# A change to a kernel

A Trainium2 kernel in raw Bass. Each change is traced through the code before it is run; then its result is given, and at the end why.

## The inputs

From the reference program:

~~~python
kernel_name = 'mk_decoder_preln_d4_seqx_r8_71f38a'
~~~

The reference program's inputs, by name, type and shape:

~~~text
x: float32 [32, 64, 128]
ctx_1024: float32 [32, 64, 128]
fside_BxS2_0: float32 [32, 64]
mask_BxS2_ff1: float32 [32, 64]
L0_attn_W: float32 [128, 384]
L0_attn_b: float32 [384]
L0_xattn_ig_kernel: float32 [384, 4]
L0_xattn_ig_bias: float32 [4]
L0_xattn_fg_kernel: float32 [384, 4]
L0_xattn_fg_bias: float32 [4]
L0_xattn_outnorm_weight: float32 [4, 32]
L0_ffn_clip_x: float32 [1]
L0_ffn_clip_down: float32 [1]
L0_ffn_w_gate: float32 [352, 128]
L0_ffn_w_up: float32 [352, 128]
L0_ffn_w_down: float32 [128, 352]
L1_attn_Wq: float32 [128, 128]
L1_attn_bq: float32 [128]
L1_attn_Wk: float32 [128, 128]
L1_attn_bk: float32 [128]
L1_attn_Wv: float32 [128, 128]
L1_attn_bv: float32 [128]
L1_attn_Wo: float32 [128, 128]
L1_attn_bo: float32 [128]
L1_attn_gamma: float32 [16]
L1_xattn_Wq: float32 [128, 128]
L1_xattn_Wk: float32 [128, 32]
L1_xattn_Wv: float32 [128, 32]
L1_xattn_Wo: float32 [128, 128]
L1_xattn_time_bias_weight: float32 []
L1_ffn_ln1_w: float32 [128]
L1_ffn_ln1_b: float32 [128]
L1_ffn_ln2_w: float32 [128]
L1_ffn_ln2_b: float32 [128]
L1_ffn_conv_w: float32 [128, 1, 3]
L1_ffn_attn_w: float32 [128, 384]
L1_ffn_proj_w: float32 [128, 128]
L1_ffn_router_w: float32 [128, 4]
L1_ffn_expert_wv: float32 [4, 128, 1024]
L1_ffn_expert_proj: float32 [4, 512, 128]
L2_attn_W_qkv: float32 [128, 384]
L2_xattn_W: float32 [128, 256]
L2_xattn_b: float32 [128]
L2_ffn_centroids: float32 [8, 128]
L2_ffn_W1: float32 [8, 128, 512]
L2_ffn_b1: float32 [8, 512]
L2_ffn_W2: float32 [8, 512, 128]
L2_ffn_b2: float32 [8, 128]
L3_attn_W_in: float32 [3072, 128]
L3_attn_b_in: float32 [3072]
L3_attn_W_out: float32 [128, 1024]
L3_attn_b_out: float32 [128]
L3_xattn_W_v: float32 [128, 128]
L3_xattn_b_v: float32 [128]
L3_xattn_W_k: float32 [128, 128]
L3_xattn_b_k: float32 [128]
L3_xattn_W_q: float32 [128, 128]
L3_xattn_b_q: float32 [128]
L3_xattn_W_o: float32 [128, 128]
L3_xattn_b_o: float32 [128]
L3_ffn_gate_w: float32 [64, 128]
L3_ffn_gate_b: float32 [64]
L3_ffn_expert_w: float32 [64, 128, 128]
L3_ffn_expert_b: float32 [64, 128]
~~~

## The kernel

This version passes the check below. Parts that the changes do not touch are left out, as marked.

~~~python
from contextlib import ExitStack
from itertools import zip_longest
import numpy as np
import concourse.bass as bass
from concourse import mybir
from concourse.alu_op_type import AluOpType as ALU
ACT = mybir.ActivationFunctionType
F32 = mybir.dt.float32
BF16 = mybir.dt.bfloat16
I32 = mybir.dt.int32
AX = mybir.AxisListType.X
RMAX = bass.bass_isa.ReduceOp.max
NSEQ, SEQ, D = 32, 64, 128
A_GROUPS = 2
HALVES = 2
P = 128
TILES = NSEQ * SEQ // P
# ... lines 18 to 22 left out
BPG = 2 * TPG
TOK = TPG * P
T2, B2, N2 = TPG // HALVES, BPG // HALVES, TOK // HALVES
# ... lines 26 to 36 left out
CONSTS = [("ident", 128), ("bd_causal", 128), ("causal", 64), ("tri01", 64), ("tri_bd", 128),
          ("blockones", 128), ("ones", 128), ("eye64", 64), ("headmask", 4), ("cos8", 8), ("sin8", 8),
          ("cosF", 64), ("sinF", 64), ("cosFq", 64), ("sinFq", 64), ("pos", 1), ("desc", 64),
          ("before", 128), ("row", 1), ("rowgroup", 4), ("rowgroup_q", 4)]
W_A = [("w0_qkv", 384), ("w0_gates", 24), ("fside", 16), ("mask", 16)]
W_D = [("w1q", 128), ("w1k", 128), ("w1v", 128), ("w1o", 128),
       ("x1q", 128), ("x1k", 128), ("x1v", 128), ("x1o", 128),
# ... lines 44 to 47 left out
VECS = [("b0q", 1), ("b0k", 1), ("b1q", 1), ("b1k", 1), ("ln1w", 1), ("ln1b", 1), ("ln2w", 1), ("ln2b", 1),
        ("conv", 3), ("b3q", 8), ("b3qs", 8), ("b3k", 8), ("b3ks", 8), ("b3xq", 1), ("b3xk", 1),
        ("b0v", 128), ("gate0b", 8), ("onw", 128), ("b1v", 64), ("b1o", 128), ("gamma", 16), ("x2bias", 128),
        ("b3v", 512), ("b3o", 128), ("b3xv", 64), ("b3xo", 128), ("gate3b", 64),
        ("clip_x", 1), ("clip_down", 1), ("tbw", 1)]
STEP0 = {"l1x": 0, "l1f": 4, "l3a": 0, "l3x": 4}
STAGE = {"l1a": "d1", "l1x": "d1", "l1f": "d1", "l3a": "d3", "l3x": "d3"}
STREAMS, PAIRS = 4, 2
# ... lines 56 to 62 stand in the diff
GROUPED = {"l1a": 0, "l1x": 1, "l1f": 2, "l3x": 0}
SC64 = 64.0 ** -0.5
N_NORMS = 4
SLOT_TILES1, SLOT_TILES2 = TILES + E1 - 1, 2 * TILES + E2 - 1
EXP1, EXP2 = 2 * DFF1 + 4 * D, DFF2 + 4 * D + 4
RING, AHEAD = 4, 2
PART_TILES = [slice(0, TILES // 2), slice(TILES // 2, TILES)]
EXPERTS, PICKS = {"m1": E1, "m2": E2}, {"m1": 1, "m2": 2}
def offsets(parts):
    at, out = 0, {}
# ... lines 73 to 78 left out
        self.sem, self.per, self.made = sem, per, 0
    def at(self, g, k):
        return g * self.per + (k + 1)
class Part:
    def __init__(self, sig, base, per):
        self.sig, self.sem, self.base, self.per = sig, sig.sem, base, per
# ... lines 85 to 90 left out
    def at(self, g, k):
        return self.base + g * self.per + (k + 1)
# ... lines 93 to 95 left out
    def did(self, ins, sig=None):
        sig = sig or self.sig
        ins.then_inc(sig.sem, 1)
        sig.made += 1
        self.last = (sig.sem, sig.made)
        return ins
    def sync(self):
        self.eng.wait_ge(*self.last)
class Work:
    def __init__(self, T, xg, xn, xnT, ctxT, qT, kT, soft, probsT, v_tm, t_a, bigD, oraw, vbd0, stats, mv, rstd, veps, mlw,
                 small, peak):
        self.T = T
        self.xg, self.xn, self.xnT, self.ctxT, self.qT, self.kT = xg, xn, xnT, ctxT, qT, kT
        self.soft, self.probsT, self.v_tm, self.t_a = soft, probsT, v_tm, t_a
        self.bigD, self.oraw, self.vbd0, self.mlw = bigD, oraw, vbd0, mlw
        self.stats, self.mv, self.rstd, self.veps, self.small, self.peak = stats, mv, rstd, veps, small, peak
# ... lines 112 to 125 left out
def first_tile(g, s):
    return round_of(g, s) * TPG + s % HALVES * T2
# ... lines 128 to 133 left out
class Banks:
    def __init__(self, filled, act_read, dve_read, psum):
        self.filled, self.read, self.psum = filled, {"act": act_read, "dve": dve_read}, psum
        self.next, self.claims = 0, [None] * BANKS
        self.fill_no, self.read_no, self.place, self.reader = {}, {}, {}, {}
# ... lines 139 to 141 left out
    def claim(self, pe, g, key, reader):
        while self.claims[self.next] is not None and self.claims[self.next] not in self.read_no:
            self.next = (self.next + 1) % BANKS
        before = self.claims[self.next]
        if before is not None:
# ... lines 147 to 150 left out
        self.reader[g, key] = reader
# ... lines 152 to 154 left out
    def fill(self, g, key, ins):
        reader, n = self.reader[g, key], self.stream(key)
        self.counts[reader][n] += 1
        self.read_no[g, key] = (reader, self.counts[reader][n])
# ... lines 159 to 161 left out
    def wait_read(self, eng, g, key):
        reader, k = self.read_no[g, key]
        eng.wait_ge(self.read[reader][self.stream(key)].sem, k)
    def take(self, eng, g, key):
        eng.wait_ge(self.filled.sem, self.fill_no[g, key])
        return self.bank(g, key)
    def done(self, own, g, key, ins):
        reader, k = self.read_no[g, key]
        own.did(ins, self.read[reader][self.stream(key)])
        assert self.read[reader][self.stream(key)].made == k, (g, key, k)
def build(nc, io, out, stop=99):
# ... lines 173 to 176 left out
    with ExitStack() as ctx:
# ... lines 178 to 190 left out
        C = {n: consts[:, o:o + k] for n, (o, k) in OC.items()}
# ... lines 192 to 202 left out
        xn = sb("xn", [P, TPG, D])
        xnT = sb("xnT", [P, TOK])
        ctxT = sb("ctxT", [P, TOK])
        region_a = sb("region_a", [P, 8192])
        region_b = sb("region_b", [P, 8192])
# ... lines 208 to 233 left out
        t_b = sb("t_b", [P, 3, TOK])
# ... lines 235 to 255 left out
        rstd = sb("rstd", [P, TPG])
# ... lines 257 to 265 left out
        bg1 = sb("bg1", [P, 4])
# ... lines 267 to 271 left out
        bigD = t_b[:, 0:2, :].rearrange("p a t -> p (a t)").rearrange("p (j n) -> p j n", j=TPG)
        ranks = t_b[:, 0:2, :].rearrange("p a (t e) -> p (a t) e", e=E3)
# ... lines 274 to 300 left out
        W0 = Work(TPG, xg=xg[:, :, :], xn=xn[:, :, :], xnT=xnT[:, :], ctxT=ctxT[:, :], qT=qT[:, :], kT=kT[:, :],
                  soft=soft[:, :, :], probsT=probsT[:, :, :], v_tm=v_tm, t_a=t_a[:, :, :], bigD=bigD, oraw=oraw,
                  vbd0=vbd0, stats=stats[:, :, :], mv=mv[:, :, :], rstd=rstd[:, :], veps=veps[:, :], mlw=mlw, small=small, peak=gm[:, 1:2])
        at = {"a": 2048, "b": BPG * 132, "c": 2048 + TPG * 132}
# ... lines 305 to 312 left out
        W1 = Work(TPG, xg=y_g, xn=in_tiles(room("a", 512)), soft=in_rows(room("a", 2048)), probsT=in_rows(room("a", 2048)),
# ... lines 314 to 317 left out
                  stats=sb("stats1", [P, TPG, 6]), mv=sb("mv1", [P, TPG, 2]), rstd=sb("rstd1", [P, TPG]),
                  veps=sb("veps1", [P, TPG]), mlw=mlw1, small=small_of[1], peak=gm[:, 7:8])
        WORK = [W0, W1]
        set0 = dict(xg=xg[:, :, :], xn=xn[:, :, :], xnT=xnT[:, :], ctxT=ctxT[:, :], qT=qT[:, :], kT=kT[:, :], soft=soft[:, :, :],
                    probsT=probsT[:, :, :], mT=mT[:, :, :], t_a=t_a[:, :, :], t_b=t_b[:, :, :], stats=stats[:, :, :], mv=mv[:, :, :],
                    rstd=rstd[:, :], veps=veps[:, :], y_g=y_g[:, :, :], oT=oT[:, :], vbd=vbd[:, :, :, :, :], hpad=hpad[:, :, :],
                    mx=mx[:, :, :], rs=rs[:, :, :], g4=g4[:, :, :], small=[small_of[i] for i in range(HALVES)])
        at.update({"a": 0, "b": 0, "c": 0})
        set1 = dict(xg=in_tiles(room("b", TOK)), xn=in_tiles(room("b", TOK)), xnT=room("b", TOK), qT=room("b", TOK), kT=room("b", TOK),
                    y_g=in_tiles(room("b", TOK)), oT=room("c", TOK))
        set1["small"] = [room("c", 256).rearrange("p (a k) -> p a k", a=8) for _ in range(HALVES)]
        set1.update(soft=in_rows(room("a", 4 * TOK)), probsT=in_rows(room("a", 4 * TOK)),
                    vbd=room("a", BPG * 144).rearrange("p (b q e d) -> p b q e d", b=BPG, q=8, e=2),
                    hpad=room("a", BPG * (SEQ + 2)).rearrange("p (s t) -> p s t", s=BPG))
        at.update({"b": 3648, "c": 1792})
        set1.update(ctxT=room("b", TOK), t_a=in_rows(room("b", 3 * TOK)), mT=in_rows(room("b", 4 * TOK)),
                    stats=room("b", 6 * TPG).rearrange("p (j k) -> p j k", j=TPG), mv=room("b", 2 * TPG).rearrange("p (j k) -> p j k", j=TPG),
                    rstd=room("b", TPG), veps=room("b", TPG), mx=room("b", 8 * TPG).rearrange("p (j k) -> p j k", j=TPG),
                    rs=room("b", 32 * HALVES).rearrange("p (i k) -> p i k", i=HALVES), g4=in_tiles(room("c", 256)), t_b=in_rows(room("c", 3 * TOK)))
        assert at["a"] <= 6144 and at["b"] <= 8192 and at["c"] <= 4096
        def half(s):
            M, i = (set0, set1)[s // HALVES], s % HALVES
            xg, xn, xnT, ctxT, qT, kT = (M[n] for n in ("xg", "xn", "xnT", "ctxT", "qT", "kT"))
            soft, probsT, mT, t_a, t_b, y_g, oT = (M[n] for n in ("soft", "probsT", "mT", "t_a", "t_b", "y_g", "oT"))
            stats, mv, rstd, veps, vbd, hpad = (M[n] for n in ("stats", "mv", "rstd", "veps", "vbd", "hpad"))
            mx, rs, g4 = (M[n] for n in ("mx", "rs", "g4"))
            T, B, N = slice(T2 * i, T2 * i + T2), slice(B2 * i, B2 * i + B2), slice(N2 * i, N2 * i + N2)
            def tiles(ap):
                return ap.rearrange("p (j e) -> p j e", j=T2)
            W = Work(T2, xg=xg[:, T, :], xn=xn[:, T, :], xnT=xnT[:, N], ctxT=ctxT[:, N], qT=qT[:, N], kT=kT[:, N],
                     soft=soft[:, T, :], probsT=probsT[:, T, :], v_tm=tiles(mT[:, 0, N]), t_a=t_a[:, :, N], bigD=None, oraw=None,
                     vbd0=None, stats=stats[:, T, :], mv=mv[:, T, :], rstd=rstd[:, T], veps=veps[:, T], mlw=None,
# ... lines 350 to 355 stand in the diff
            return W
        HALF = [half(s) for s in range(STREAMS)]
        def context_of(s):
            return ("ctxT_d", "ctxT_x")[s // HALVES]
        g_flat = g4[:, :, :].rearrange("p j e -> p (j e)")
        PT = STREAMS * T2
        W_PICK = Work(PT, xg=None, xn=None, xnT=None, ctxT=None, qT=None, kT=None, soft=None, probsT=None, v_tm=None,
                      t_a=g_flat.rearrange("p (a n) -> p a n", a=2), bigD=None, oraw=None, vbd0=None, stats=None, mv=None, rstd=None,
                      veps=None, mlw=None, small=mlw[:, 5:10, :], peak=None)
        W_PICK.logits, W_PICK.turned = g_flat[:, 0:64], g_flat[:, 64:128]
        W_PICK.gT = t_b[0:E2, 0:2, :]
# ... lines 367 to 372 left out
        def bc(ap, shape):
            return ap.to_broadcast(shape)
# ... lines 375 to 377 left out
        def stage(d, name, s):
            base = sum(ROUNDS[e] * SIGNALS[e][name] for e in SIGNALS if e < d)
            return Part(sig(("d_" + name, s), 0), base, SIGNALS[d][name])
        def norm_sig(ph, name):
            return sig(ph + "_" + name, N_NORMS) if ph[0] == "a" else stage(ph[0:2], name, int(ph[3:]))
# ... lines 383 to 397 left out
        def part_key(name, part, what):
            return 0, ((name, STREAMS), what, part)
        def all_scattered(eng, name, part):
            rows = {"m1": 0, "m2": TILES}[name] + PICKS[name] * PART_TILES[part].stop
            eng.wait_ge(scattered(), 16 * rows)
# ... lines 403 to 414 left out
        def _(pe):
# ... lines 416 to 425 left out
            def turn(B, g, key, src, reader="act", T=TPG):
                b = B.claim(pe, g, key, reader)
                for j in range(T):
                    src_j = src(j)
                    ins = tr(b[:, P * j:P * j + P], src_j)
                B.fill(g, key, ins)
            def norm_turn(B, g, key, xn_sig, n, W):
                def src(j):
# ... lines 434 to 436 left out
                    return W.xn[:, j, :]
                turn(B, g, key, src, T=W.T)
            def full(B, g, key, w, rhs, reader):
                b = B.claim(pe, g, key, reader)
                B.fill(g, key, mm(b[:, 0:rhs.shape[1]], w, rhs))
            def token_rows(B, g, key, lhs, rhs, n, reader="dve"):
                b = B.claim(pe, g, key, reader)
# ... lines 444 to 450 left out
            for i in range(2):
                pe.wait_ge(sig("setup_diag", 2).sem, i + 1)
                full(S_, 0, ("ct_rows", i), C["blockones"], t_a[:, i, :], "dve")
                full(S_, 0, ("mask_rows", i), C["blockones"], t_b[:, i, :], "dve")
# ... lines 455 to 468 left out
            def single_head(B, g, t, wqkv, n_ln, xn_sig, probs, W):
# ... lines 470 to 472 left out
                full(B, g, (t, "q"), wqkv[:, 0:D], W.xnT[:, :], "act")
                full(B, g, (t, "k"), wqkv[:, D:2 * D], W.xnT[:, :], "act")
# ... lines 475 to 482 left out
                turn(B, g, (t, "pT"), lambda j: W.soft[:, 0, P * j:P * j + P], T=W.T)
# ... lines 484 to 545 left out
            def xi_turn(q):
                pe.wait_ge(sig("b_xq", GROUPS).sem, q + 1)
                turn(B_, 0, ("xiT", q), lambda j: xn_all[:, TOK * q + P * j:TOK * q + P * j + P])
            xi_turn(0)
            for q in range(GROUPS):
                B_.wait_read(pe, 0, ("xiT", q))
                for c in range(NCH0):
                    for name, w, reader in (("gate", wgT, "act"), ("up", wuT, "dve")):
                        b = B_.claim(pe, 0, (name, q, c), reader)
# ... lines 555 to 583 left out
            def project_out(g, t, W, w):
                D_.wait_read(pe, g, (t, "o"))
                turn(D_, g, (t, "oT"), lambda j: W.o_tm[:, j, :], T=T2)
                yield
                D_.wait_read(pe, g, (t, "oT"))
# ... lines 589 to 596 stand in the diff
                def scores(i):
                    b = D_.claim(pe, g, (t, "s", i), "dve")
                    wait_grouped(g, (t, "q"), s, i)
                    for tt in range(2):
                        for e in range(2):
                            q = 2 * tt + e
                            ins = mm(b[64 * e:64 * e + 64, 256 * tt:256 * tt + 256], seq(W.grouped4[i], q),
                                     W.mT[:, :, SEQ * q:SEQ * q + SEQ])
                    D_.fill(g, (t, "s", i), ins)
                def probs_turn(i):
                    b = D_.claim(pe, g, (t, "pT", i), "act")
                    EX = stage(STAGE[t[0]], "exp", s)
# ... lines 609 to 624 left out
            def program_d1(g, s, W):
                XN = stage("d1", "xn", s)
                yield
                t = ("l1a", s)
                norm_turn(D_, g, (t, "xnT"), XN, 0, W)
                yield
# ... lines 631 to 637 stand in the diff
                    if n < 4:
                        b = D_.claim(pe, g, (t, "s", n), "dve")
                        wait_grouped(g, (t, "k"), s, n)
                        for q in range(4):
                            for e in range(2):
                                o = SEQ * q
                                ins = mm(b[64 * e:64 * e + 64, P * q:P * q + P], W.grouped4[n][:, o:o + SEQ],
# ... lines 645 to 653 left out
                wait_load(pe, context_of(s), g)
                full(D_, g, (t, "k"), C["x1k"], W.ctxT, "act")
                yield
                norm_turn(D_, g, (t, "xnT"), XN, 1, W)
# ... lines 658 to 664 stand in the diff
                yield
                yield
                t = ("l1f", s)
                norm_turn(D_, g, (t, "xnT"), XN, 2, W)
                yield
                READY = stage("d1", "ready", s)
                pe.wait_ge(READY.sem, READY.at(g, 0))
                b = D_.claim(pe, g, (t, "qk"), "dve")
                for j in range(T2):
                    ins = mm(b[:, 256 * j:256 * j + 256], tile(W.xnT, j), C["f1qk"])
                D_.fill(g, (t, "qk"), ins)
# ... lines 676 to 683 stand in the diff
                yield
                t = ("l1m", s)
                norm_turn(D_, g, (t, "xnT"), XN, 3, W)
                yield
            def program_d2(g, s, W):
                XN = stage("d2", "xn", s)
                yield
                yield from single_head(D_, g, ("l2a", s), C["w2_qkv"], 0, XN, stage("d2", "exp", s), W)
# ... lines 692 to 696 left out
                READY = stage("d2", "ready", s)
                pe.wait_ge(READY.sem, READY.at(g, 0))
                b = D_.claim(pe, g, (t, "out"), "dve")
                for j in range(T2):
# ... lines 701 to 707 left out
            def pick_experts(name, g):
                t, E = ("l1m" if name == "m1" else "l2m"), EXPERTS[name]
                b = D_.claim(pe, g, ((t, STREAMS), "logits"), "dve")
                for s in range(STREAMS):
                    D_.wait_read(pe, g, ((t, s), "xnT"))
                    for j in range(T2):
                        k = T2 * s + j
# ... lines 715 to 717 left out
            def expert_bias(g):
# ... lines 719 to 728 left out
                for i in range(2):
                    b = D_.claim(pe, g, (t, "bias", i), "dve")
# ... lines 731 to 733 left out
                    D_.fill(g, (t, "bias", i), ins)
                yield
            def program_d3(g, s, W):
                XN = stage("d3", "xn", s)
# ... lines 738 to 741 left out
                def heads8(hh):
                    t = ("l3a", s, hh)
                    for k, names in enumerate((("w3q", "w3qs"), ("w3k", "w3ks"))):
                        for c in range(4):
                            for i in range(2):
                                o = P * (4 * hh + c)
                                full(D_, g, (t, "p", k, c, i), C[names[i]][:, o:o + P], W.xnT, "dve")
                        yield
                    for i in range(T2):
# ... lines 751 to 758 left out
                    QK = stage("d3", "ready", s)
# ... lines 760 to 773 left out
                    for j in range(T2):
                        b = D_.claim(pe, g, (t, "pT", j), "act")
                        EX = stage("d3", "exp", s)
# ... lines 777 to 781 left out
                    for j in range(T2):
                        b = D_.claim(pe, g, (t, "o", j), "dve")
                        D_.wait_read(pe, g, (t, "pT", j))
                        D_.wait_read(pe, g, (t, "v", T2 - 1))
# ... lines 786 to 792 left out
                    for j in range(T2):
# ... lines 794 to 800 left out
                    D_.wait_read(pe, g, (t, "oT", T2 - 1))
                    for j in range(T2):
# ... lines 803 to 809 left out
                full(D_, g, (t, "k"), C["x3k"], W.ctxT, "act")
# ... lines 811 to 815 left out
                full(D_, g, (t, "q"), C["x3q"], W.xnT, "act")
# ... lines 817 to 819 left out
            def route(name, part):
                E, own = EXPERTS[name], PART_TILES[part]
                hot = counted[name][:, own, :]
                n = own.stop - own.start
                b = R_.claim(pe, *part_key(name, part, "count"), "dve")
                made = sig(name + "_hot", 0)
                pe.wait_ge(made.sem, part + 1)
# ... lines 827 to 835 left out
                pe.wait_ge(sig(name + "_table", 1).sem, part + 1)
# ... lines 837 to 919 left out
            R_.wait_read(pe, 0, ("bias", GROUPS - 1))
# ... lines 921 to 946 left out
        def _(act):
            def run(own, o, i, f=ACT.Copy, sig_=None, **k):
                own.did(nc.scalar.activation(o, i, f, **k), sig_)
            def evac(B, own, g, key, o, width=512, view=None, rows=slice(0, P), f=ACT.Identity, **k):
                b = B.take(act, g, key)[rows, 0:width]
                B.done(own, g, key, nc.scalar.activation(o, view(b) if view else b, f, **k))
            def masked(B, own, g, key, bias, W):
                b = B.take(act, g, key)
                for r in range(4):
                    ins = nc.scalar.activation(W.mT[:, r, :], b[:, 0:N2], ACT.Identity, scale=C["headmask"][:, r:r + 1],
                                               **({"bias": bias[:, r:r + 1]} if bias is not None else {}))
# ... lines 958 to 960 left out
            def exp_and_log(own, x, y, z, sig_):
                run(own, y, x, ACT.Exp)
                own.sync()
                run(own, z, y, ACT.Ln, sig_, bias=C_tiny)
            def grouped(own, g, key, scale, bias, s, W):
                b = D_.take(act, g, key)
                for i in range(4):
                    ins = nc.scalar.activation(W.grouped4[i], b[:, 0:N2], ACT.Identity, scale=scale[:, i:i + 1],
                                               **({"bias": bias[:, i:i + 1]} if bias is not None else {}))
                    if i < 3:
                        own.did(ins, stage(STAGE[key[0][0]], "rowgroup", s))
                D_.done(own, g, key, ins)
            def single_head(B, own, g, t, shift, exp, bq=None, bk=None, W=None, newton=False):
                evac(B, own, g, (t, "xnT"), W.xnT, P * W.T)
                yield
                evac(B, own, g, (t, "q"), W.qT, P * W.T, **({"bias": bq} if bq is not None else {}))
                evac(B, own, g, (t, "k"), W.kT, P * W.T, **({"bias": bk} if bk is not None else {}))
                yield
                act.wait_ge(shift.sem, shift.at(g, 0))
                if newton:
                    exp_and_log(own, W.soft[:, 0, :], W.soft[:, 1, :], W.soft[:, 2, :], exp)
                else:
                    run(own, W.soft[:, 0, 0:P * W.T], W.soft[:, 0, 0:P * W.T], ACT.Exp, exp)
# ... lines 984 to 989 left out
            run(own, gm[:, 4:5], C["clip_x"], ACT.Exp, scale=-1.0)
            run(own, gm[:, 5:6], C["clip_down"], ACT.Exp, sig("setup_clip", 1), scale=-1.0)
            T = sig("setup_tdiff", 2)
            for i in range(2):
                act.wait_ge(T.sem, T.at(0, i))
                run(own, tbias[:, 8 * i:8 * i + 8, :], tbias[:, 8 * i:8 * i + 8, :], ACT.Ln,
                    sig("setup_tlog", 2), bias=1.0)
            def program_a(own, g, s, W):
# ... lines 998 to 1007 left out
                run(own, W.mlw[:, 1, :], W.mlw[:, 0, :], ACT.Exp, scale=-1.0)
                own.sync()
                run(own, W.mlw[:, 2, :], W.mlw[:, 1, :], ACT.Ln, sig(("a_softplus", s), 1), bias=1.0)
# ... lines 1011 to 1023 left out
                run(own, W.mlw[:, 9, :], W.mlw[:, 8, :], ACT.Exp, sig(("a_expmax", s), 1), scale=-1.0)
                own.sync()
                for j in range(TPG):
                    run(own, W.bigD[:, j, :], W.soft[:, j, 256:512], ACT.Ln, sig(("a_dlog", s), 4), bias=C_tiny)
# ... lines 1028 to 1038 left out
            for q in range(GROUPS):
                if q > 0:
                    B_.take(act, 0, ("up", q - 1, NCH0 - 1))
                evac(B_, own, 0, ("xiT", q), xiT[:, :], bias=C_negmagic)
                if q == 0:
                    act.wait_ge(sig("b_scales", 1).sem, 1)
                for c in range(NCH0):
                    if q > 0:
                        B_.wait_read(act, 0, ("up", q - 1, c))
                    evac(B_, own, 0, ("gate", q, c), soft[0:FF0C, c, :], rows=slice(0, FF0C), f=ACT.Silu,
                         scale=wsc[0:FF0C, 8 + c:9 + c])
            own = Own(act, sig("act_done", 0))
            for q in range(GROUPS):
# ... lines 1052 to 1054 left out
                run(own, hi[:, :, :], h_all[:, :, TOK * q:TOK * q + TOK], ACT.Identity, sig("c_hi", GROUPS),
                    bias=C_negmagic[0:FF0C, :])
            def softmax_heads(own, g, t, s, W):
                d = STAGE[t[0]]
                SH, EX = stage(d, "shift", s), stage(d, "exp", s)
                for n in range(7):
                    if 2 <= n < 6:
                        evac(D_, own, g, (t, "pT", n - 2), W.probsT[:, n % 2, :])
                    if n < 4:
                        p = W.soft[:, n % 2, :]
                        if t[0] == "l3x":
                            D_.wait_read(act, g, (t, "s", n))
                            run(own, p, p, ACT.Exp, EX, scale=SC8)
                        else:
                            act.wait_ge(SH.sem, SH.at(g, STEP0[t[0]] + n))
                            run(own, p, p, ACT.Exp, EX)
                    yield
            def program_d1(own, g, s, W):
                yield
                t = ("l1a", s)
# ... lines 1075 to 1081 stand in the diff
                evac(D_, own, g, (t, "oT"), W.oT, N2)
                yield
                t = ("l1x", s)
                masked(D_, own, g, (t, "k"), None, W)
# ... lines 1086 to 1092 stand in the diff
                yield
                yield
                yield
                t = ("l1f", s)
                evac(D_, own, g, (t, "xnT"), W.hpad[:, :, 2:SEQ + 2], N2, view=lambda b: b.rearrange("p (s t) -> p s t", s=B2),
                     scale=C["ln1w"], bias=C["ln1b"])
# ... lines 1099 to 1105 stand in the diff
                yield
                yield
                t = ("l1m", s)
                evac(D_, own, g, (t, "xnT"), W.xnT, N2, scale=C["ln2w"], bias=C["ln2b"])
                yield
            def program_d2(own, g, s, W):
                yield
                yield from single_head(D_, own, g, ("l2a", s), stage("d2", "shift", s), stage("d2", "exp", s), W=W)
                yield
                yield
                evac(D_, own, g, (("l2x", s), "xnT"), W.xnT, N2)
# ... lines 1117 to 1119 left out
                evac(D_, own, g, (t, "xnT"), W.xnT, N2)
# ... lines 1121 to 1126 left out
            def expert_bias(own, g):
                for i in range(2):
                    evac(D_, own, g, (("l2m", STREAMS), "gT", i), W_PICK.gT[:, i, :], rows=slice(0, E2))
                yield
                yield
            def program_d3(own, g, s, W):
                yield
                evac(D_, own, g, (("l3a", s), "xnT"), W.xnT, N2)
                yield
                def heads8(hh):
# ... lines 1137 to 1140 left out
                    SH, EX = stage("d3", "shift", s), stage("d3", "exp", s)
# ... lines 1142 to 1145 left out
                    for j in range(T2):
# ... lines 1147 to 1149 left out
                    for j in range(T2):
# ... lines 1151 to 1157 left out
                evac(D_, own, g, (t, "xnT"), W.xnT, N2)
                yield
                grouped(own, g, (t, "q"), C["rowgroup"], bg3, s, W)
                yield
                yield from softmax_heads(own, g, t, s, W)
                evac(D_, own, g, (t, "oT"), W.oT, N2)
            def experts(own, name, tiles):
                def turned(k):
                    if name == "m1":
                        evac(R_, own, 0, (name, "xT", k), slotsT[k % RING], P, scale=C["ln2w"], bias=C["ln2b"])
                    else:
                        evac(R_, own, 0, (name, "xT", k), slotsT[k % RING], P)
                def up(k):
# ... lines 1171 to 1178 left out
                    for c in range(4):
                        o = DFF2 + 4 * D + c
                        ins = nc.scalar.activation(hidden[k % AHEAD][:, P * c:P * c + P], b[:, P * c:P * c + P], ACT.Gelu,
                                                   bias=exp_w[k % RING][:, o:o + 1])
# ... lines 1183 to 1206 left out
            four_streams(program_d1, "d1", "m1")
# ... lines 1208 to 1216 left out
            for q in range(GROUPS):
                evac(R_, own, 0, ("oneT", q), oneT[q], rows=slice(0, E3))
            for g in range(PASSES):
# ... lines 1220 to 1223 left out
                for q in range(QPP):
# ... lines 1225 to 1228 left out
                    evac(E_, own, g, ("y", q, 0), y_blocks[:, q, 0:512], rows=slice(0, BLOCK))
        @block.vector
        def _(dve):
            V = nc.vector
            def norm_stats(own, g, src, ph, W):
# ... lines 1234 to 1237 left out
                for j in range(W.T):
                    own.did(V.bn_aggr(W.mv[:, j, :], W.stats[:, j, :]), norm_sig(ph, "var") if j == W.T - 1 else None)
            def norm_scale(own, g, src, dst, ph, n_rstd, xn_sig, W):
                R = norm_sig(ph, "rstd")
                dve.wait_ge(R.sem, R.at(g, n_rstd))
                for j in range(W.T):
                    own.did(V.tensor_scalar(dst[:, j, :], src[:, j, :], W.mv[:, j, 0:1], W.rstd[:, j:j + 1],
# ... lines 1245 to 1261 left out
            def single_head(B, own, g, t, bv, dst, shift, exp, W, probs=None):
# ... lines 1263 to 1278 left out
                dve.wait_ge(exp.sem, exp.at(g, 0))
# ... lines 1280 to 1327 left out
            own.did(V.tensor_scalar(bg1[:, :], C["rowgroup"], C["b1k"], None, ALU.mult))
            own.did(V.tensor_scalar(bg3[:, :], C["rowgroup"], C["b3xq"], None, ALU.mult))
# ... lines 1330 to 1369 left out
            def program_a(own, g, s, W):
# ... lines 1371 to 1403 left out
                own.did(V.tensor_tensor(W.bigD[:, :, :].rearrange("p j (h t) -> p (j h) t", h=4),
                                        bc(C["eye64"].unsqueeze(1), [P, 16, SEQ]),
                                        bc(W.mlw[:, 5, :].unsqueeze(2), [P, 16, SEQ]), ALU.mult), sig(("a_wdiag", s), 1))
                yield
                def log_decay(j):
                    b = A_.take(dve, g, (t, "w", j))
                    sd = heads(W.soft[:, j, 0:256], 4)
                    A_.done(own, g, (t, "w", j), V.tensor_tensor(sd, heads(b[:, 0:256], 4), bc(C["causal"].unsqueeze(1), [P, 4, SEQ]), ALU.add))
# ... lines 1412 to 1414 left out
                    own.did(V.tensor_tensor(sd, sd, bc(W.mlw[:, 6, 4 * j:4 * j + 4].unsqueeze(2), [P, 4, SEQ]), ALU.subtract),
# ... lines 1416 to 1433 left out
                def per_head(i):
                    return bc(W.mlw[:, i, :].unsqueeze(2), [P, 16, 32])
# ... lines 1436 to 1456 left out
                own.did(V.tensor_tensor(heads(W.t_a[:, 0, :], 4), heads(W.t_a[:, 0, :], 4), bc(C["onw"].unsqueeze(1), [P, TPG, D]), ALU.mult))
# ... lines 1458 to 1469 left out
                norm_scale(own, g, W.xg, W.xn, ph, 3, XN, W)
                own.sync()
                own.did(V.tensor_reduce(W.peak, W.xn[:, :, :].rearrange("p j d -> p (j d)"), AX, ALU.max, apply_absolute_value=True))
                own.did(V.tensor_copy(xn_all[:, bass.ds((g * A_GROUPS + s) * TOK, TOK)], W.xn[:, :, :].rearrange("p j d -> p (j d)")))
# ... lines 1474 to 1524 left out
            for q in range(GROUPS):
# ... lines 1526 to 1529 left out
                C_.done(own, 0, ("down", q), V.scalar_tensor_tensor(y, heads(b, TPG), gm[:, 2:3], bc(wdsB[:, :].unsqueeze(1), [P, TPG, D]),
# ... lines 1531 to 1535 left out
            def values(own, g, t, W, bias):
# ... lines 1537 to 1539 left out
                for e in range(2):
                    r = slice(64 * e, 64 * e + 64)
                    o = W.vbd[r, :, :, e, 0:8]
                    i = b[r, 0:N2].rearrange("p (s q d) -> p s q d", s=B2, q=8)
                    if bias is None:
                        ins = V.tensor_copy(o, i)
                    else:
                        ins = V.tensor_tensor(o, i, bc(bias[r, :].rearrange("p (q d) -> p q d", q=8).unsqueeze(1), [64, B2, 8, 8]), ALU.add)
# ... lines 1548 to 1553 stand in the diff
                dst = heads(W.o_tm.rearrange("p t d -> p (t d)"), 32)
                if t[0] == "l1a":
                    dve.wait_ge(sig("decay_ready", 1).sem, 1)
                    own.did(V.tensor_copy(W.rs.rearrange("p (t h) -> p t h", t=2), bc(decay[:, :].unsqueeze(1), [P, 2, 16])))
                else:
                    own.did(V.reciprocal(W.rs, o[:, :, 8]))
                own.sync()
                D_.done(own, g, (t, "o"), V.tensor_tensor(dst, o[:, :, 0:8], bc(W.rs.unsqueeze(2), [P, 32, 8]), ALU.mult))
            def add_out(own, g, key, dst):
                b = D_.take(dve, g, key)
                D_.done(own, g, key, V.tensor_tensor(dst, dst, heads(b[:, 0:N2], T2), ALU.add))
                own.sync()
            def add_bias(own, dst, bias):
                own.sync()
                own.did(V.tensor_tensor(dst, dst, bc(bias.unsqueeze(1), [P, T2, D]), ALU.add))
                own.sync()
            def soft_step(own, g, key, s, slot, p, mask, W):
                b = D_.take(dve, g, key).rearrange("p (t h k) -> p t h k", t=2, h=4)
                m = W.mx[:, slot, :].rearrange("p (t h) -> p t h", t=2)
                if mask is None:
                    own.did(V.tensor_reduce(m, b, AX, ALU.max))
                    own.sync()
                    D_.done(own, g, key, V.tensor_tensor(p, b, bc(m.unsqueeze(3), [P, 2, 4, SEQ]), ALU.subtract))
# ... lines 1577 to 1579 left out
                d = STAGE[key[0][0]]
                own.did(V.tensor_reduce(m, p, AX, ALU.max), stage(d, "max", s))
            causal2 = bc(C["causal"].unsqueeze(1).unsqueeze(1), [P, 2, 4, SEQ])
# ... lines 1583 to 1590 left out
            def program_d1(own, g, s, W):
                XN = stage("d1", "xn", s)
                ph = "d1_%d" % s
                tiles = slice(first_tile(g, s), first_tile(g, s) + T2)
                norm_stats(own, g, x_all[:, tiles, :], ph, W)
                own.did(V.tensor_copy(W.xg, x_all[:, tiles, :]))
                own.sync()
                yield
# ... lines 1599 to 1604 stand in the diff
                for n in range(5):
                    if n < 4:
                        b = D_.take(dve, g, (t, "s", n))
                        D_.done(own, g, (t, "s", n), V.tensor_tensor(heads(W.probsT[:, n % 2, :], 8), heads(b, 8),
                                                                  bc(C["tri01"].unsqueeze(1), [P, 8, SEQ]), ALU.mult))
# ... lines 1610 to 1612 left out
                yield
                add_out(own, g, (t, "out"), W.xg)
                norm_stats(own, g, W.xg, ph, W)
                yield
                t = ("l1x", s)
# ... lines 1618 to 1623 stand in the diff
                yield
                add_out(own, g, (t, "out"), W.xg)
                norm_stats(own, g, W.xg, ph, W)
                yield
# ... lines 1628 to 1632 left out
                norm_scale(own, g, W.y_g, W.xn, ph, 3, XN, W)
# ... lines 1634 to 1641 left out
                own.did(V.scalar_tensor_tensor(xs, W.hpad[:, :, 2:SEQ + 2], conv[:, 2:3], xs, ALU.mult, ALU.add), stage("d1", "ready", s))
                b = D_.take(dve, g, (t, "qk"))
                src = b.rearrange("p (j h d) -> p j h d", j=2, h=32)
                dst = W.t_b[:, 0:2, :].rearrange("p j (h d) -> p j h d", h=32)
                tmp = W.t_a[:, 0:2, :].rearrange("p j (h d) -> p j h d", h=32)
                for j in range(T2):
                    def table(name, a, z):
                        return bc(C[name][:, a:z].unsqueeze(1), [P, 32, z - a])
# ... lines 1650 to 1652 left out
                    if j < T2 - 1:
                        own.did(ins)
                D_.done(own, g, (t, "qk"), ins)
                own.sync()
# ... lines 1657 to 1662 stand in the diff
                add_out(own, g, (t, "out"), W.y_g)
                norm_stats(own, g, W.y_g, ph, W)
                yield
                t = ("l1m", s)
# ... lines 1667 to 1669 left out
            def program_d2(own, g, s, W):
                XN = stage("d2", "xn", s)
                ph = "d2_%d" % s
                tiles = slice(first_tile(g, s), first_tile(g, s) + T2)
# ... lines 1674 to 1679 left out
                norm_scale(own, g, W.xg, W.xn, ph, 0, XN, W)
# ... lines 1681 to 1683 left out
                own.did(V.tensor_scalar(heads(W.t_a[:, 0, :], B2), bc(W.small[:, 5, 0:B2].unsqueeze(2), [P, B2, SEQ]), 1.0 / SEQ,
                                        None, ALU.mult), stage("d2", "ready", s))
                yield
                yield from single_head(D_, own, g, ("l2a", s), None, W.xg, stage("d2", "shift", s), stage("d2", "exp", s), W)
                norm_stats(own, g, W.xg, ph, W)
                yield
                norm_scale(own, g, W.xg, W.xn, ph, 1, XN, W)
# ... lines 1691 to 1693 left out
                D_.done(own, g, (("l2x", s), "out"), V.tensor_tensor(x_all[:, tiles, :], W.xg, heads(b[:, 0:N2], T2), ALU.add))
# ... lines 1695 to 1729 left out
            def expert_shares(own, g):
# ... lines 1731 to 1739 left out
                own.did(V.tensor_tensor(share, share, bc(part_of.unsqueeze(2), [P, PT, E2]), ALU.mult), sig("m2_shares", 1))
                own.sync()
            def expert_bias(own, g):
                yield
                for i in range(2):
                    b = D_.take(dve, g, (("l2m", STREAMS), "bias", i))
                    xs = x_all[:, PT * g + TPG * i:PT * g + TPG * i + TPG, :]
                    D_.done(own, g, (("l2m", STREAMS), "bias", i), V.tensor_tensor(xs, xs, heads(b, TPG), ALU.add))
                own.sync()
                yield
            def program_d3(own, g, s, W):
                XN = stage("d3", "xn", s)
                ph = "d3_%d" % s
                tiles = bass.ds(g * TPG + s * T2, T2)
                if s == 0:
                    wait_gathered(dve, "m2", g)
                for y, gate in zip((y_first, y_second), gate_of):
                    for j in range(T2):
                        k = TPG * g + T2 * s + j
                        own.did(V.scalar_tensor_tensor(W.xg[:, j, :], y[:, k, :], gate[:, k:k + 1],
                                                       x_all[:, k, :] if gate is gate_of[0] else W.xg[:, j, :], ALU.mult, ALU.add))
# ... lines 1761 to 1763 left out
                norm_scale(own, g, W.xg, W.xn, ph, 0, XN, W)
                add_bias(own, W.xg, C["b3o"])
                yield
                QK = stage("d3", "ready", s)
                def heads8(hh):
                    t = ("l3a", s, hh)
                    for k, names in enumerate((("b3q", "b3qs"), ("b3k", "b3ks"))):
                        for c in range(4):
# ... lines 1772 to 1774 left out
                            for i, (buf, table) in enumerate(((W.t_a, "sinF" if k else "sinFq"), (W.t_b, "cosF" if k else "cosFq"))):
                                b = D_.take(dve, g, (t, "p", k, c, i))
                                D_.done(own, g, (t, "p", k, c, i), V.scalar_tensor_tensor(
                                    heads(buf[:, n % 3, :], B2), heads(b[:, 0:N2], B2), C[names[i]][:, 4 * hh + c:4 * hh + c + 1],
                                    bc(C[table].unsqueeze(1), [P, B2, SEQ]), ALU.add, ALU.mult))
# ... lines 1780 to 1782 left out
                    for i in range(T2):
                        b = D_.take(dve, g, (t, "v", i))
                        for e in range(2):
                            r = slice(64 * e, 64 * e + 64)
                            bias = C["b3v"][r, 256 * hh:256 * hh + 256].rearrange("p (q d) -> p q d", q=4)
                            ins = V.tensor_tensor(W.vbd3[r, 2 * i:2 * i + 2, :, e, :],
                                                  b[r, :].rearrange("p (s q d) -> p s q d", s=2, q=4),
                                                  bc(bias.unsqueeze(1), [64, 2, 4, 64]), ALU.add)
# ... lines 1791 to 1797 left out
                    EX = stage("d3", "exp", s)
                    dve.wait_ge(EX.sem, EX.at(g, 2 * hh + 1))
                    for j in range(T2):
# ... lines 1801 to 1827 left out
            def route(own, name, part):
# ... lines 1829 to 1832 left out
                seen, blocks, shift, moved, more, ends, nb = (route_s[:, i, 0:E] for i in (2, 3, 4, 5, 6, 7, 8))
# ... lines 1834 to 2020 left out
                R_.done(own, 0, ("bias", q), V.tensor_tensor(xs, xs, heads(b, TPG), ALU.add))
# ... lines 2022 to 2033 left out
        def _(pool):
# ... lines 2035 to 2040 left out
                own.did(G.tensor_tensor(W.rstd[:, :], W.veps[:, :], neghalf[:, 0:W.T], ALU.pow), norm_sig(ph, "rstd"))
# ... lines 2042 to 2083 left out
                    own.did(G.tensor_tensor(p, p, bc(m.unsqueeze(3), [P, 2, 4, SEQ]), ALU.subtract), stage(d, "shift", s))
# ... lines 2085 to 2131 left out
            def scatter(name, part, lead, pace):
                yield from pause(lead)
                picks = PICKS[name]
                rows = [rows_of(slot) for slot in slots_of[name]]
                pool.wait_ge(sig(name + "_slots", 0).sem, picks * (part + 1))
# ... lines 2137 to 2143 left out
            def gather(name, groups, tiles, pace):
# ... lines 2145 to 2147 left out
                rows = [rows_of(slot) for slot in slots_of[name]]
# ... lines 2149 to 2197 left out
        def _(sp):
# ... lines 2199 to 2207 left out
            def experts(name, tiles, width, table):
                rows = {}
# ... lines 2210 to 2433 left out
~~~

## The check

Each version is built for the chip and then run in the instruction-level simulator with its race detector on. The run must end, and the outputs must be finite and agree with the reference within bounds. A version can fail by a data race, a semaphore race, a deadlock, NaN or inf, wrong values, a read of memory that it has not written, or a refusal by the build. The simulator fills memory that was never written with NaN and refuses most reads of bytes that still belong to an earlier tile. The race detector takes semaphore waits and drains, with what follows from them, as order. Queue order serves between TensorE's matmuls and transposes, except in the row-tile case below; on another engine it does not order a compute instruction's write after an earlier compute instruction's read, whatever the distance. It also counts as data races, when nothing orders them, two engines on one PSUM bank and 32-partition quadrant, reads included; two matmuls from different row tiles of one tiling mode into one bank and quadrant; and two Pool instructions in which different Q7 cores both read or both write the same 16 partitions, the cores being counted from each operand's start partition. A wait on an engine's compute instruction covers its earlier compute instructions. Most reads of SBUF or PSUM bytes last written under another tensor's name are refused, padding included.

## Change 1, to the kernel above

~~~diff
--- before.py
+++ after.py
@@ -56,7 +56,7 @@
 ROUNDS = {"d1": PAIRS, "d2": PAIRS, "d3": GROUPS}
 ROUND_STEPS = {"d1": 36, "d2": 8}
 PICK_STEPS = {"m1": 1, "m2": 2}
-SIGNALS = {"d1": {"xn": 8, "var": 5, "rstd": 5, "max": 8, "shift": 8, "exp": 8, "rowgroup": 9, "ready": 2},
+SIGNALS = {"d1": {"xn": 8, "var": 5, "rstd": 5, "max": 8, "shift": 8, "exp": 8, "rowgroup": 3, "ready": 2},
            "d2": {"xn": 6, "var": 3, "rstd": 3, "max": 0, "shift": 1, "exp": 1, "rowgroup": 0, "ready": 1},
            "d3": {"xn": 4, "var": 2, "rstd": 2, "max": 4, "shift": 4, "exp": 8, "rowgroup": 3, "ready": 16}}
 LAG = 0
@@ -350,6 +350,7 @@
                      small=M["small"][i], peak=None)
             W.y_g, W.oT, W.t_b, W.mT, W.vbd, W.hpad = y_g[:, T, :], oT[:, N], t_b[:, :, N], mT[:, :, N], vbd[:, B], hpad[:, B, :]
             W.mx, W.rs, W.g4 = mx[:, T, :], rs[:, i, :], g4[:, T, :]
+            W.grouped3 = t_b[:, 0:3, N]
             W.grouped4 = [t_b[:, 0, N], t_b[:, 1, N], t_b[:, 2, N], qT[:, N]]
             W.o_tm = tiles(t_a[:, 2, N])
             W.acts, W.o3, W.oT3, W.qk3, W.vbd3 = acts[:, :, :, N], o3[:, T, :], oT3[:, :, N], qk3[:, :, :, N], vbd3[:, B]
@@ -589,8 +590,9 @@
                 token_rows(D_, g, (t, "out"), W.oT, w, D)
             def wait_grouped(g, key, s, i):
                 if i < 3:
-                    RG = stage(STAGE[key[0][0]], "rowgroup", s)
-                    pe.wait_ge(RG.sem, RG.at(g, 3 * GROUPED[key[0][0]] + i))
+                    d, n = STAGE[key[0][0]], GROUPED[key[0][0]]
+                    RG = stage(d, "rowgroup", s)
+                    pe.wait_ge(RG.sem, RG.at(g, n if d == "d1" else i))
                 else:
                     D_.wait_read(pe, g, key)
             def softmax_heads(g, t, s, W):
@@ -631,7 +633,7 @@
                 D_.wait_read(pe, g, (t, "xnT"))
                 wait_load(pe, "wd")
                 full(D_, g, (t, "q"), C["w1q"], W.xnT, "act")
-                full(D_, g, (t, "k"), C["w1k"], W.xnT, "act")
+                full(D_, g, (t, "k"), C["w1k"], W.xnT, "dve")
                 values(g, t, W, W.xnT, C["w1v"])
                 yield
                 for n in range(5):
@@ -658,7 +660,7 @@
                 yield
                 values(g, t, W, W.ctxT, C["x1v"])
                 D_.wait_read(pe, g, (t, "xnT"))
-                full(D_, g, (t, "q"), C["x1q"], W.xnT, "act")
+                full(D_, g, (t, "q"), C["x1q"], W.xnT, "dve")
                 yield
                 yield from softmax_heads(g, t, s, W)
                 yield from project_out(g, t, W, C["x1o"])
@@ -676,8 +678,8 @@
                 yield
                 values(g, t, W, W.xnT, C["f1v"])
                 pe.wait_ge(READY.sem, READY.at(g, 1))
-                for i, name in ((1, "k"), (0, "q")):
-                    turn(D_, g, (t, name), lambda j: W.t_b[:, j, P * i:P * i + P], T=T2)
+                for i, name, reader in ((1, "k", "act"), (0, "q", "dve")):
+                    turn(D_, g, (t, name), lambda j: W.t_b[:, j, P * i:P * i + P], reader, T=T2)
                 yield
                 yield from softmax_heads(g, t, s, W)
                 yield from project_out(g, t, W, C["f1o"])
@@ -1075,7 +1077,6 @@
                 evac(D_, own, g, (t, "xnT"), W.xnT, N2)
                 yield
                 masked(D_, own, g, (t, "q"), bm1, W)
-                grouped(own, g, (t, "k"), C["rowgroup"], bg1, s, W)
                 yield
                 for n in range(5):
                     yield
@@ -1086,7 +1087,6 @@
                 yield
                 evac(D_, own, g, (t, "xnT"), W.xnT, N2)
                 yield
-                grouped(own, g, (t, "q"), C["rowgroup_q"], None, s, W)
                 yield
                 yield from softmax_heads(own, g, t, s, W)
                 evac(D_, own, g, (t, "oT"), W.oT, N2)
@@ -1099,7 +1099,6 @@
                 yield
                 yield
                 masked(D_, own, g, (t, "k"), None, W)
-                grouped(own, g, (t, "q"), C["rowgroup_q"], None, s, W)
                 yield
                 yield from softmax_heads(own, g, t, s, W)
                 evac(D_, own, g, (t, "oT"), W.oT, N2)
@@ -1548,6 +1547,17 @@
                     if e == 0:
                         own.did(ins)
                 D_.done(own, g, (t, "v"), ins)
+            def grouped(own, g, key, scale, bias, s, W):
+                b = D_.take(dve, g, key)[:, 0:N2].unsqueeze(1)
+                for o, i, n in ((W.grouped3, 0, 3), (W.grouped4[3].unsqueeze(1), 3, 1)):
+                    part, rows = bc(b, [P, n, N2]), bc(scale[:, i:i + n].unsqueeze(2), [P, n, N2])
+                    if bias is None:
+                        ins = V.tensor_tensor(o, part, rows, ALU.mult)
+                    else:
+                        ins = V.scalar_tensor_tensor(o, part, bias, rows, ALU.add, ALU.mult)
+                    if n == 3:
+                        own.did(ins, stage(STAGE[key[0][0]], "rowgroup", s))
+                D_.done(own, g, key, ins)
             def head_out(own, g, t, W):
                 b = D_.take(dve, g, (t, "o"))
                 o = b[:, 0:288].rearrange("p (h d) -> p h d", h=32)
@@ -1599,6 +1609,7 @@
                 t = ("l1a", s)
                 norm_scale(own, g, W.xg, W.xn, ph, 0, XN, W)
                 yield
+                grouped(own, g, (t, "k"), C["rowgroup"], C["b1k"], s, W)
                 values(own, g, t, W, C["b1v"])
                 add_bias(own, W.xg, C["b1o"])
                 yield
@@ -1618,6 +1629,7 @@
                 norm_scale(own, g, W.xg, W.xn, ph, 1, XN, W)
                 yield
                 values(own, g, t, W, None)
+                grouped(own, g, (t, "q"), C["rowgroup_q"], None, s, W)
                 yield
                 mask = bc(tbias[:, tiles, :].unsqueeze(2), [P, 2, 4, SEQ])
                 yield from softmax_heads(own, g, t, s, W, mask)
@@ -1657,6 +1669,7 @@
                 own.did(V.tensor_tensor(W.t_b[:, 0:2, :], W.t_b[:, 0:2, :], W.t_a[:, 0:2, :], ALU.add), stage("d1", "ready", s))
                 yield
                 values(own, g, t, W, None)
+                grouped(own, g, (t, "q"), C["rowgroup_q"], None, s, W)
                 yield
                 yield from softmax_heads(own, g, t, s, W, causal2)
                 yield
~~~

### Trace

1. The hunks in order.
 - SIGNALS: `"rowgroup"` for d1 goes from 9 to 3.
 - `half`: new view `W.grouped3 = t_b[:, 0:3, N]`.
 - `wait_grouped`: for d1 one value per call (`n`), for d3 still `i`.
 - PE l1a: the `"k"` bank gets reader `"dve"`.
 - PE l1x: the `"q"` bank gets reader `"dve"`.
 - PE l1f: the `"k"` turn keeps `"act"`, the `"q"` turn gets `"dve"`.
 - ScalarE: three `grouped` calls are removed (l1a, l1x, l1f).
 - VectorE: a new `grouped` writes `t_b` rows 0 to 2 and `qT` from a PSUM bank, followed by three calls.

2. Shapes. TILES = 2048/128 = 16. With STREAMS 4, PAIRS 2 and T2 = 2 the tiles come to 16, so TPG = 4, TOK = 512, N2 = 256. `grouped3` is [128,3,256]. `part` is the bank broadcast over n, `rows` is `scale[:, i:i+n]` broadcast over 256. The first trip covers rows 0 to 2 (n=3), the second covers `grouped4[3].unsqueeze(1)` (n=1, scale column 3). All four factors are covered.

3. Legality. Each instruction has one PSUM tensor input (`part`); `rows` and the pointer scalar lie in SBUF. The Trainium skill allows a VectorE instruction one PSUM tensor input and does not count pointer scalars. All operands start at partition 0, so no quadrant split arises.

4. Arithmetic. The old l1a form was `rowgroup*x + bg1` with `bg1 = rowgroup*b1k`. The new one is `(x + b1k)*rowgroup`, which is equal. l1x and l1f use `x*rowgroup_q` with no bias, as before. `C["b1k"]` and `C["rowgroup"]` are already read by VectorE for `bg1`. `rowgroup_q` is a column block of the same `consts` tensor; its load line is left out.

5. Signal counts. Per round VectorE now makes three `rowgroup` increments, one per call, on the n==3 instruction. In round 0 the waits are 1, 2, 3 for GROUPED 0, 1, 2; in round 1 they are 4, 5, 6. The d3 base is 2*3 + 2*0 = 6, and ScalarE's own `grouped` for l3x makes 3 per group, waited as 7, 8, 9. The counts close.

6. Order of reads per reader and stream. PE fills for VectorE in l1a are k then v, and VectorE does `grouped`, then `values`. In l1x they are v then q, and VectorE does `values`, `grouped`. In l1f they are qk, v, q, in the same order on VectorE. The assertion in `done` holds. Each new read also stands in the same step as its fill, and in l1f READY 1 is raised in an earlier VectorE step, so no wait cycle shows.

7. Does VectorE overwrite `t_b` in l1f while PE still transposes it? `turn` does k (i=1) and then q (i=0), and `grouped` starts with `D_.take` of q. A wait on PE's last q transpose covers the earlier k ones. VectorE's own earlier access to `t_b` was signalled as READY, which PE awaited before the turns. This closes. In l1x the q fill comes after PE's l1a score matmuls, so those reads of `t_b` and `qT` are also over.

8. Does PE see the three `t_b` rows and `qT`? For i<3 it waits on `rowgroup`, for i=3 on `D_.wait_read(pe, g, key)`, which is raised by the n=1 instruction. This closes for the grouped operand.

9. The other score operand is `W.mT`. ScalarE's `masked` writes it: `nc.scalar.activation(W.mT[:, r, :], b[:, 0:N2], ...)`. What made PE wait for that? Before the change, l1a on ScalarE was `masked(... (t, "q") ...)` followed by `grouped(... (t, "k") ...)`. PE's wait on `rowgroup` was a wait on a later ScalarE instruction, so it covered the four mT writes. The removed `grouped` carried that cover away.

10. Trace l1a after the change, first trip. PE fills q, k, v and yields. Then for n=0 come `D_.claim`, `wait_grouped(g, (t, "k"), s, n)` and the matmul loop, printed without a gap. The wait is for `rowgroup` >= 1, an increment of VectorE. VectorE made it after waiting for PE's fill of k alone. ScalarE's `masked` of q runs beside it, four activations after the fill of q. The printed start of the call shows `W.grouped4[n][:, o:o+SEQ]`; its remaining argument is left out, but mT is what `masked` has just prepared from q, and the twin line in `scores` reads `W.mT[:, :, SEQ * q:SEQ * q + SEQ]`. At n=3 `D_.wait_read` names k, now a VectorE read, so it does not help either.

11. Could another wait order it? The earlier `D_.wait_read(pe, g, (t, "xnT"))` is on a ScalarE instruction before `masked`. PE's `values` runs before the yield; its body is left out, but it is also called in l1x before that stage's q is filled, so a general wait on the q read cannot stand in it. What remains is `D_.claim`, which waits for the read of a bank's former contents. That is incidental: with LAG 0 the four streams claim q, k, v each, 12 banks, before stream 0 claims its first score bank. With 8 banks and no skipping, claim 12 reuses claim 4, which is stream 1's k, a VectorE read. BANKS itself is left out. Only a lucky rotation would hide the race.

12. l1x: ScalarE does `masked` of k, then `evac` of xnT, and PE executes `D_.wait_read(pe, g, (t, "xnT"))` before filling q. That wait covers the mT writes, so l1x is ordered.

13. l1f: ScalarE does `masked` of k in the same step as VectorE's `grouped` of q. `scores` again has only a claim and `wait_grouped`, now pointing at VectorE; nothing printed waits for k's read. Part of `softmax_heads` is left out, so this is a second, less certain place of the same fault. A rotation that happened to cover l1a would need to cover this one too: with 6 banks claim 12 there reuses claim 6, stream 2's v, a VectorE read.

14. Weighing. Operands, counts, fill order and the overwrites of `t_b` and `qT` close. The l1a scores read mT with no wait on the ScalarE instructions that write it, since that order came only from the moved `grouped`. The race detector takes semaphore waits as order, and here none joins ScalarE's write to PE's read. The forecast is a data race on mT in SBUF, first in l1a of d1, with l1f as a second site. The remaining doubt is the unseen bank count and the left-out lines.

Verdict before the run: it fails with a data race (chance of passing: 10 in 100).

### Result

The version failed with a data race.

~~~text
RaceCondition: Single-core race (core 0)
READ(region_b) without proper synchronization with prior op WRITE(region_b) which is Activation instruction #165, but this READ is only synchronized with Activation instructions through #164.
Prior Instruction I-9489 : ACT Activation wait:S[psum_filled]>=171 out=[dt.float32@region_b_set+5952:[[8192, 128], [1, 256]]] in=[dt.float32@psum_set+1024:[[4096, 128], [1, 256]], dt.float32@bm1_set:[[4, 128], [1, 1]], dt.float32@consts_set+832:[[1310, 128], [1, 1]], 0] func=ActivationFunctionType.Identity  update:S[act_done]++1
Current Instruction I-947 :  PE Matmult wait:S[d_rowgroup_3]>=1 out=[dt.float32@psum_set:[[4096, 64], [1, 128]]] in=[dt.float32@region_b_set+5952:[[8192, 128], [1024, 2], [1, 64]], dt.float32@region_c_set+2304:[[4096, 128], [1, 64]]] start_tensor_calc=True stop_tensor_calc=True tile_size=(128, 64) tile_position=(0, 0) 
~~~

## Trying a fix

Steps 9 and 10 found this: `region_b` at 5952 is stream 3's `mT`, Activation #165 is a `masked` write using `bm1`, and Matmult I-947 waits only `d_rowgroup_3` >= 1, now VectorE's. PE needs `masked`'s bank read; `wait_grouped` also mends step 13's l1f.

~~~diff
--- before.py
+++ after.py
@@ -594,4 +594,6 @@
                     RG = stage(d, "rowgroup", s)
                     pe.wait_ge(RG.sem, RG.at(g, n if d == "d1" else i))
+                    if d == "d1" and i == 0:
+                        D_.wait_read(pe, g, (key[0], "q" if key[1] == "k" else "k"))
                 else:
                     D_.wait_read(pe, g, key)
~~~

Before its first score matmul PE now waits for ScalarE's read of the other bank: q in l1a, k in l1x and l1f. `masked` likely signals that read on its last activation, which covers all four `mT` writes. No increment is added and counts stay. The old `rowgroup` wait lay later on ScalarE at the same place, so a new deadlock is unlikely. A second fault hidden by this early stop is the main risk. Chance of passing: 83 in 100.

The patched version passed the check.

The run confirms that the added read wait ends the reported race and that no second fault shows; the patched version was not run on a chip. It cures the fault. In l1x the wait asks for nothing that the earlier xnT wait did not already order. The factor copies stay on VectorE, so nothing of the change is given up. The forecast's "likely" about `masked` rests on left-out lines, and the l1f site was not tested alone.

## Why change 1 failed

A wait on an engine's compute instruction covers that engine's earlier compute instructions. In the passing kernel ScalarE's `grouped` came after `masked`, so PE's `rowgroup` wait also protected the mT writes. The deciding rule, that two engines are ordered only by semaphore waits and what follows from them, is the checker's, and the Trainium skill says the same of its independent engines. On a chip PE could multiply stale mT (not run).

The trace in hindsight. Steps 9 and 10 decided it. Step 11 is wrong about stream 0: it looks only at the claim of the score bank, though PE's earlier claims wait too. With 8 banks, claim 8 (counted from 0) reuses claim 0, stream 0's q, so PE has already waited for that `masked`. Step 13 makes the same omission: with 6 banks, claim 7 there reuses claim 1, stream 0's k.

Step 10 took the remaining matmul argument, a left-out line, from `scores`; the message confirms mT, with a two-row pattern.

Step 11 rested on the left-out BANKS and worked only stream 0, while the message names stream 3. Counted the same way with 8 banks, stream 3's q is claim 9 and its first score claim 15, six apart, which fits banks 2 and 0 in the message; claim 15 reuses claim 7, a VectorE read. Claims 8, 11 and 14 reuse claims 0, 3 and 6, the q banks of streams 0, 1 and 2, so PE waits for each of those reads before that stream's first score. That would explain why no earlier stream is reported, and it fits PE being ordered through #164. This is inferred, since BANKS and the waiting lines of `claim` are left out.

No run showed step 13's l1f fault by itself; the patched version's added wait covers it by waiting for k.

To carry over. When a step moves to another engine and its semaphore goes with it, list every earlier read and write of the old engine that waits on that semaphore also covered, and check that each access which relied on that cover is still ordered after it, by a wait on that engine or by what follows from other waits.
